# A change to a kernel

A Trainium2 kernel in raw Bass. Each change is traced through the code before it is run; then its result is given, and at the end why.

## The inputs

From the reference program:

~~~python
kernel_name = 'mk_sandwich_d1_jaxref_r4_2019e7'
~~~

The reference program's inputs, by name, type and shape:

~~~text
L0_attn_x: float32 [4, 1024, 512]
L0_attn_w_qkv: float32 [1536, 512]
L0_attn_b_qkv: float32 [1536]
L0_attn_w_out: float32 [512, 512]
L0_attn_b_out: float32 [512]
L0_ffn_router_weight: float32 [8, 512]
L0_ffn_gate_up_proj: float32 [8, 704, 512]
L0_ffn_down_proj: float32 [8, 512, 352]
L0_ffn_sh_gate_w: float32 [1408, 512]
L0_ffn_sh_up_w: float32 [1408, 512]
L0_ffn_sh_down_w: float32 [512, 1408]
L0_ffn_shared_gate_w: float32 [1, 512]
~~~

## The kernel

This version passes the check below. Parts that the changes do not touch are left out, as marked.

~~~python
import itertools
import math
from contextlib import ExitStack
import numpy as np
import concourse.bass as bass
from concourse import mybir
ALU = mybir.AluOpType
ACT = mybir.ActivationFunctionType
F32 = mybir.dt.float32
F32R = mybir.dt.float32r
I32 = mybir.dt.int32
AX = mybir.AxisListType
P = 128
D = 512
KT = D // P
HEADS, HD = 16, 32
GH = P // HD
G = HEADS // GH
TOK = 512
NC = TOK // P
NB = 8
SEQ = 1024
NCH = NB * NC
E, I_MOE, I_SH = 8, 352, 1408
NT = I_SH // P
NF = NB * NT
R = E + 1
EPS = 1e-5
RSQRT_GUESS = float(0x5F3759DF)
UNIT = 768
WGU, WDN = 2, 3
RAW = 3
NW = 16
WAS = 4
WAR = 2 * KT
RWW = (KT - 1) * R + P
GT = 256
NG = (2 * NB * TOK + E * (GT - 1)) // GT
SUB = GT // P
NJ = NG * SUB
NZ = NG // 3
ZROWS = NJ * P // NZ
GU = 2 * I_MOE
DT = 3
DROWS = (P, P, I_MOE - 2 * P)
XG = 8
FW = 16
LEAD = 8
FINALS_FROM = 4
DX = D + 2
NY = 4
BEFORE = 7
INTERLEAVED = 62
PERIOD, FILL_FROM = 44, 60
F_MOE = BEFORE * NT
PLACES = {
# ... lines 57 to 59 left out
    "N1": (3.45, 4, 5.45, 6.45,),
    "T1": (5.2, 6.53, 7.2, 8.2,),
    "wa": (7.18, 7.36, 7.54, 7.72, 10.45, 10.01, 12.45, 13.45, 14.45, 15.45, 16.45, 17.3, 23.15, 23.3, 23.45, 23.6,),
    "QK": (10, 11, 12, 13.15, 14, 15, 16, 16.71,),
    "xr": (24, 24.3, 44.45, 44.67,),
    "Z": (16.22, 18.45, 20.6, 21.3, 25.39, 26.39, 28.54, 28.94, 33.94, 33.63, 36.79, 37.49, 42.17, 43.65, 45.1, 45.87,),
    "KT": (18, 27.12, 35.35, 42.87,),
    "S": (19, 20, 22, 23.75, 27.39, 27.94, 30.85, 30.94, 35.49, 36.49, 38.49, 39.49, 43.87, 44.87, 46.87, 47.87,),
    "V": (21.15, 21.85, 23.3, 23.85,),
    "IP": (21.6, 24.6, 29.39, 31.94, 37.79, 40.49, 46.32, 48.87,),
    "ST": (25, 32.94, 41.49, 49.87,),
    "OUT": (28.27, 35.39, 43.94, 50.87,),
    "LO": (36.6, 51,),
    "LN": (37.6, 53.57,),
    "L": (38.45, 53.52,),
    "LX": (39.23, 54.8,),
    "x1o": (41.23, 39.67, 54.3, 52.1,),
    "T2": (41.6, 42.6, 56, 56.74,),
    "xto": (58.7,),
    "R1": (57.21,),
    "R2": (58.88,),
    "SM1": (59.42,),
    "SM2": (60.46,),
    "SM3": (61.11,),
    "SM4": (61.47,),
    "CM": (63.97,),
    "RK": (64.43,),
    "sc": (61.09,),
    "PG": (66.45,),
# ... lines 89 to 91 left out
OPENING = {
# ... lines 93 to 109 left out
ARGS = {"Z": (NC, G), "S": (NC, G), "IP": (NC, 2)}
def attention_offsets(a):
    s = []
    for kind, places in PLACES.items():
        if a == 0:
            places = OPENING.get(kind, places)
        shape = ARGS.get(kind, (len(places),) if len(places) > 1 else ())
        for args, at in zip(itertools.product(*(range(n) for n in shape)), places):
            s.append((at, (kind, a, *args)))
    if a == 0:
        for i in range(NZ):
            s.append((20 + 8 * (i // G) + i % G, ("zf", a, i)))
    return s
# ... lines 123 to 142 left out
def ffn_last(n):
    return [("HH", n), ("HL", n)] + ffn_down(n)
def ffn_down(n):
    f, t = divmod(n, NT)
    out = [("DN", n)]
    if t == NT - 1:
        for c in range(NC):
            out += [("EV", f, c), ("sho", f, c)]
    return out
# ... lines 152 to 155 left out
    def split(kind, n):
        if g + 1 < NG and live:
            out.append((kind, g + 1, n))
# ... lines 159 to 170 left out
        out += [("GU", j, 2), ("GU", j, 3), ("MS", j)]
    if j:
        out += [("MD", j - 1), ("yo", j - 1)]
        if j - 1 + XG < NJ:
            out += [("xg", j - 1 + XG)]
    for n in ((2, 3) if s == 0 else (1, 2)):
        split("WG" if s == 0 else "WD", n)
    if live:
        if s == 0 and g + 3 < NG:
            out += [("rgu", g + 3)]
        if s == 1 and g + 2 < NG:
            out += [("rdn", g + 2)]
    return out
def final_chunk(q):
    return [("FX", q), ("fo", q)]
PASSES = {"T1": 2, "QK": 12, "V": 12, "KT": 2, "S": 4, "IP": 6, "ST": 4, "OUT": 12, "T2": 2, "R1": 12, "R2": 2, "RK": 1,
          "GA": 12, "UP": 12, "DN": 12}
def passes(pieces):
    return sum(PASSES.get(p[0], 0) for p in pieces)
def schedule():
    seq = []
    placed = sorted(((PERIOD * a + at, piece) for a in range(NB) for at, piece in attention_offsets(a)),
                    key=lambda x: x[0])
    parts = [p for n in range(INTERLEAVED) for p in ffn_parts(n)]
    total = sum(max(1, passes([p])) for at, p in placed if at >= FILL_FROM) + sum(passes(p) for p in parts)
    given, filled = 0, 0
    for at, piece in placed:
        if at >= FILL_FROM:
            if not given:
                seq += [("raw", u) for u in range(RAW)]
                for half in range(2):
# ... lines 202 to 254 left out
PIECES = schedule()
PARTS = {"N1A": "V", "N1B": "V", "N1": "A", "W": "AV", "T1": "PAV", "QK": "PA", "V": "PV", "KT": "PV", "Z": "A", "S": "PV",
         "IP": "PAV", "ST": "PV", "OUT": "PV", "LO": "V", "LN": "A", "L": "V", "LX": "A", "T2": "PAV", "R1": "PA", "R2": "PV",
         "SM1": "AV", "SM2": "V", "SM3": "V", "SM4": "V", "CM": "V", "RK": "PV", "PG": "V",
         "SPL": "AV", "GA": "P", "UP": "P", "SI": "AV", "HH": "A", "HL": "V", "DN": "P", "EV": "A",
         "WG": "AV", "WD": "AV", "GU": "P", "HT": "PAV", "XT": "PAV", "MS": "AV", "MD": "PA",
# ... lines 261 to 263 left out
ORDER = {e: [p for p in PIECES if e in PARTS[p[0]]] for e in "PAVSG"}
PLACE = {e: {p: i + 1 for i, p in enumerate(ORDER[e])} for e in "PAV"}
BANKED = [p for p in ORDER["P"] if p[0] in
          ("T1", "QK", "V", "KT", "S", "IP", "ST", "OUT", "T2", "R1", "R2", "RK")]
ALONE = sum(p in BANKED for p in ORDER["P"][:ORDER["P"].index(("GA", 0))])
BANK = {p: i % 8 if i < ALONE else 6 + i % 2 for i, p in enumerate(BANKED)}
def bank_before(piece):
    i = BANKED.index(piece)
    return next((p for p in reversed(BANKED[:i]) if BANK[p] == BANK[piece]), None)
def last_alone(bank):
    return next(p for p in reversed(BANKED[:ALONE]) if BANK[p] == bank)
def done(engine, *piece):
    return PLACE[engine][piece]
R_THR = 0
R_LE = R_THR + 16
R_GIDX = R_LE + E * E
R_PCOL = R_GIDX + NG
R_TRI = R_PCOL + 1
R_W = R_TRI + P
def build(nc, x, w_att, w_ffn, w_gu, w_dn, w_router, b_qk, b_v, b_out, t_mask, t_dq, t_dk, t_lam, t_blk, t_ident,
          t_rank, t_newton, t_route, t_ids, out):
    x_d = x.rearrange("(b c p) d -> b c p d", b=NB, c=NC)
    out_d = out.rearrange("(n p) d -> n p d", p=P)
    xt_d = nc.dram_tensor("xt_scratch", [NB, 2, P, KT * TOK], F32, kind="Internal").ap()
    acc_d = nc.dram_tensor("ffn_out", [NB * TOK + GT, D], F32, kind="Internal").ap()
    ws_d = nc.dram_tensor("att_w_split", [NW, 2, P, D], F32, kind="Internal").ap()
    xs_d = nc.dram_tensor("x1_normed_by_expert", [NJ * P, DX], F32, kind="Internal").ap()
    wgu_d = w_gu.rearrange("e p n -> (e p) n")
    wdn_d = w_dn.rearrange("e p n -> (e p) n")
    with ExitStack() as ctx:
        def sb(name, shape, dt=F32, scope=ctx):
            return scope.enter_context(nc.sbuf_tensor(name, [P] + shape, dt))
        def sem(name):
            return ctx.enter_context(nc.semaphore(name))
        ident = sb("identity", [P])
        newton = sb("newton", [4])
        rank = sb("rank", [E])
        route = sb("route", [R_W])
        ones = sb("ones", [P])
        oh = [sb(f"one_hot{k}", [NCH, E]) for k in range(2)]
# ... lines 304 to 316 left out
        shs = sb("shared_staged", [2, D])
        def ffn_small(scope, tag):
            hid = sb("hidden" + tag, [TOK], scope=scope)
            return (hid, hid, sb("hidden_hi" + tag, [TOK], F32R, scope=scope),
                    sb("hidden_lo" + tag, [TOK], F32R, scope=scope))
        phase1 = ExitStack()
        small1 = ffn_small(phase1, "")
        mask = sb("decay_mask", [HEADS, P], scope=phase1)
        dq = sb("decay_q", [G, P], scope=phase1)
        dk = sb("decay_k", [D], scope=phase1)
        lam = sb("state_decay", [G], scope=phase1)
        blk = sb("own_block", [P], scope=phase1)
        bqk = sb("bias_qk", [8], scope=phase1)
        bv = sb("bias_v", [D], scope=phase1)
        bo = sb("bias_out", [D], scope=phase1)
        rw_hi = sb("router_hi", [RWW], F32R, scope=phase1)
        rw_lo = sb("router_lo", [RWW], F32R, scope=phase1)
        wa_hi = sb("att_w_hi", [WAS, D], F32R, scope=phase1)
        wa_lo = sb("att_w_lo", [WAS, D], F32R, scope=phase1)
        xin = sb("x_in", [NC, D], scope=phase1)
        nst = sb("x_stats", [NC, 6], scope=phase1)
        nmv = sb("x_mean_var", [NC, 2], scope=phase1)
        nvs = sb("x_var_scaled", [4, NC], scope=phase1)
        nrstd, nrtmp = sb("x_rstd", [NC], scope=phase1), sb("x_rstd_tmp", [NC], scope=phase1)
        nshift = sb("x_shift", [NC], scope=phase1)
        pst, pmv = sb("pair_stats", [2, 6], scope=phase1), sb("pair_mean_var", [2, 2], scope=phase1)
        pvs, prtmp = sb("pair_var_scaled", [4, 2], scope=phase1), sb("pair_rstd_tmp", [2], scope=phase1)
        orstd, oshift = sb("projected_rstd", [2], scope=phase1), sb("projected_shift", [2], scope=phase1)
        lrstd, lshift = sb("x1_rstd", [2], scope=phase1), sb("x1_shift", [2], scope=phase1)
        xn2 = sb("x1_normed", [NC, DX], scope=phase1)
        xa_hi = sb("x_normedT_hi", [KT, TOK], F32R, scope=phase1)
        xa_lo = sb("x_normedT_lo", [KT, TOK], F32R, scope=phase1)
        xs_hi = sb("xT_staged_hi", [KT, TOK], F32R, scope=phase1)
        xs_lo = sb("xT_staged_lo", [KT, TOK], F32R, scope=phase1)
        qT = sb("qT", [G, TOK], scope=phase1)
        kT = sb("kT", [G, TOK], scope=phase1)
# ... lines 353 to 362 left out
        x1 = sb("x1", [2, D], scope=phase1)
        lgT = state_new[:, :, :].rearrange("p g d -> p (g d)")
        lg = sb("logits", [NC, R], scope=phase1)
        sm = {n: sb("router_" + n, [NC, w], scope=phase1) for n, w in [
            ("max", 1), ("d", E), ("e", E), ("z", 1), ("sum", 1), ("rcp", 1), ("p", E), ("m1", 1), ("m2", 1),
            ("oh", E), ("key", E), ("km", 1), ("s", 1), ("rs", 1)]}
        chosen = sb("chosen", [NC, E], scope=phase1)
        before = sb("chosen_before", [NC + 1, E], scope=phase1)
        posE = sb("pos_by_expert", [NC, E], scope=phase1)
        posT = sb("pos_masked", [2, NC, E], scope=phase1)
        cnt, pages, new, cum, page_end, page_base, away, fresh, had, had_end = (sb(n, [E], scope=phase1) for n in (
            "count", "pages", "pages_new", "pages_cum", "page_end", "page_base", "page_away", "page_fresh", "pages_had",
            "pages_had_end"))
        total = sb("pages_total", [1], scope=phase1)
        owner, owner_new, later = (sb(n, [NG], scope=phase1) for n in ("page_owner", "page_owner_new", "page_later"))
        above = sb("count_above", [E, 16], scope=phase1)
        upto_new = sb("pages_new_upto", [E, E], scope=phase1)
        past = sb("page_past", [NG, E], scope=phase1)
        rw_raw = xn2[:, 1, 0:RWW]
        unused_row = [xn2[:, 2 + i, :] for i in range(SUB)]
        raw_flat = raw[:, :, :].rearrange("p r u -> p (r u)")
        def wa_raw(u):
            i = u % WAR
            if i < KT:
                return raw_flat[:, i * D:(i + 1) * D]
            return (shs if i < KT + 2 else o)[:, i % 2, :]
        phase1.close()
        phase2 = ExitStack()
        sgm = sb("moe_silu", [2, I_MOE], scope=phase2)
        hidm = sb("moe_hidden", [2, I_MOE], scope=phase2)
        ht_hi = sb("moe_hT_hi", [DT, P], F32R, scope=phase2)
        ht_lo = sb("moe_hT_lo", [DT, P], F32R, scope=phase2)
        y = sb("moe_y", [NY, D], scope=phase2)
        xg = sb("moe_x", [XG, DX], scope=phase2)
# ... lines 397 to 414 left out
        ps = ctx.enter_context(nc.psum_tensor("banks", [P, 8, D], F32))
# ... lines 416 to 419 left out
        mxt, mht = ps[:, 6, :], ps[:, 7, 0:DT * P]
        const_in, late_in = sem("const_in"), sem("late_const_in")
        const_v, const_a, const_p = sem("const_v"), sem("const_a"), sem("const_p")
        p_piece, a_piece, v_piece = sem("pe_piece"), sem("act_piece"), sem("dve_piece")
        v_step = sem("dve_step")
# ... lines 425 to 443 left out
        N_CONST, N_LATE = 3, 11
        def small(n):
            return small1 if n < F_MOE else small3
        def pool_piece(pool, kind, *args):
# ... lines 448 to 463 left out
            elif kind == "xto":
                a, = args
                pool.wait_ge(v_piece, done("V", "T2", a, NC - 1))
                pool.dma_start(out=xt_d[a, 0], in_=xs_hi[:, :, :].rearrange("p k t -> p (k t)").bitcast(F32)).then_inc(xt_out, 16)
                pool.dma_start(out=xt_d[a, 1], in_=xs_lo[:, :, :].rearrange("p k t -> p (k t)").bitcast(F32)).then_inc(xt_out, 16)
            elif kind == "sc":
                a, = args
                pool.wait_ge(v_piece, max(done("V", "RK", a), done("V", "SM4", a)))
                if a == 0:
                    pool.wait_ge(xs_zero, 16 * SUB * NZ)
                for k in range(2):
                    for c in range(NC):
                        pool.indirect_dma_start(
                            out=xs_d[:, :], out_offset=bass.IndirectOffsetOnAxis(ap=posi[:, NC * a + c, k:k + 1], axis=0),
                            in_=xn2[:, c, :], in_offset=None).then_inc(xs_out[c], 16)
                    if k == 0:
                        for c in range(NC):
                            pool.wait_ge(xs_out[c], 32 * a + 16)
                        pool.tensor_copy(xn2[:, :, D], cw2[:, :]).then_inc(second_weight, 1)
                        pool.wait_ge(second_weight, a + 1)
            elif kind == "sho":
# ... lines 485 to 526 left out
        def last_use(a, u):
            if u < 0:
                a, u = a - 1, u + NW
            return ("QK", a, u) if u < 8 else ("V" if u < 12 else "OUT", a, NC - 1)
        def w_landed(a, u):
            return 32 * ((a - 1) * (NW // WAS) + u // WAS + 1)
        def sp_piece(sp, kind, *args):
            if kind == "xin":
                a, c = args
                if a:
                    sp.wait_ge(p_piece, done("P", "T1", a - 1, c))
                sp.dma_start(out=xin[:, c, :], in_=x_d[a, c]).then_inc(x_in[c], 16)
            elif kind == "xr":
# ... lines 540 to 598 left out
        def fin_in_count(q):
            return 16 * (q // FW + 1)
        def three(pe, out_ap, l_hi, l_lo, r_hi, r_lo, start, stop):
            pe.matmul(out_ap, l_hi, r_hi, start=start, stop=False)
            pe.matmul(out_ap, l_hi, r_lo, start=False, stop=False)
            return pe.matmul(out_ap, l_lo, r_hi, start=False, stop=stop)
        def bank_of(piece):
            return ps[:, BANK[piece], :]
        def pe_evicted(pe, old):
            if "A" in PARTS[old[0]]:
                pe.wait_ge(a_piece, done("A", *old))
            if "V" in PARTS[old[0]]:
                pe.wait_ge(v_piece, done("V", *old))
        def pe_bank(pe, piece):
            old = bank_before(piece)
            if old:
                pe_evicted(pe, old)
            return bank_of(piece)
        def pe_attention(pe, piece):
            kind, a, *args = piece
            b = pe_bank(pe, piece)
            if kind in ("T1", "T2"):
                c, = args
                pe.wait_ge(a_piece, done("A", "N1", a, c) if kind == "T1" else done("A", "LX", a, c // 2))
                normed = xn2[:, c, 0:D] if kind == "T2" else xin[:, c, :]
                for k in range(KT):
                    mm = pe.transpose(b[:, k * P:(k + 1) * P], normed[:, k * P:(k + 1) * P], ident[:, :])
            elif kind == "QK":
# ... lines 627 to 631 left out
                if m == 0:
                    pe.wait_ge(v_piece, done("V", "T1", a, NC - 1))
                for k in range(KT):
                    ks = slice(k * P, (k + 1) * P)
                    mm = three(pe, b, wa_hi[:, m % WAS, ks], wa_lo[:, m % WAS, ks], xa_hi[:, k, :], xa_lo[:, k, :],
                               k == 0, k == KT - 1)
            elif kind == "V":
                c, = args
                cs = slice(c * P, (c + 1) * P)
                if c == 0:
                    if a:
# ... lines 643 to 646 left out
                for k in range(KT):
                    mm = three(pe, b, xa_hi[:, k, cs], xa_lo[:, k, cs], wa_hi[:, k, :], wa_lo[:, k, :],
                               k == 0, k == KT - 1)
            elif kind == "KT":
                c, = args
                if c == 0:
                    pe.wait_ge(a_piece, done("A", "QK", a, 7))
                for g in range(G):
                    mm = pe.transpose(b[:, g * P:(g + 1) * P], kT[:, g, c * P:(c + 1) * P], ident[:, :])
            elif kind == "S":
                c, g = args
                pe.wait_ge(a_piece, done("A", "Z", a, c, g))
                mm = pe.matmul(b, kT[:, g, c * P:(c + 1) * P], qz[:, g % 2].rearrange("p h t -> p (h t)"),
                               start=True, stop=True)
            elif kind == "IP":
                c, half = args
                pe.wait_ge(v_piece, max(done("V", "S", a, c, 2 * half + 1), done("V", "V", a, c), done("V", "KT", a, c)))
                for gl in range(2):
                    g = 2 * half + gl
                    cols = slice(gl * P, (gl + 1) * P)
                    pe.matmul(b[:, cols], state[:, g, :], qd[:, g, :], start=(gl == 0), stop=False,
                              skip_group_check=True)
                    for j in range(GH):
                        r = slice(j * HD, (j + 1) * HD)
                        mm = pe.matmul(b[r, cols], v[:, c, g * P + j * HD:g * P + (j + 1) * HD],
                                       probs[:, g % 2, j, :], start=False, stop=(gl == 1), skip_group_check=True)
            elif kind == "ST":
                c, = args
                for g in range(G):
                    gs = slice(g * P, (g + 1) * P)
                    mm = pe.matmul(b[:, gs], kd[:, gs], v[:, c, gs], start=True, stop=True)
            elif kind == "OUT":
                c, = args
                if c == 0:
                    if a:
                        for k in range(KT):
                            pe.wait_ge(wa_in[k], w_landed(a, 12 + k))
                    else:
                        pe.wait_ge(v_piece, done("V", "W", a, 15))
                pe.wait_ge(v_piece, done("V", "IP", a, c, 1))
                for k in range(KT):
                    mm = three(pe, b, oT_hi[:, k, :], oT_lo[:, k, :], wa_hi[:, k, :], wa_lo[:, k, :],
                               k == 0, k == KT - 1)
            elif kind == "R1":
                pe.wait_ge(v_piece, done("V", "T2", a, NC - 1))
                for k in range(KT):
                    ks = slice(k * R, k * R + P)
                    mm = three(pe, b, rw_hi[:, ks], rw_lo[:, ks], xs_hi[:, k, :], xs_lo[:, k, :],
                               k == 0, k == KT - 1)
            elif kind == "R2":
                pe.wait_ge(a_piece, done("A", "R1", a))
                for c in range(NC):
                    mm = pe.matmul(b[:, c * R:(c + 1) * R], lgT[0:R, c * P:(c + 1) * P], ident[0:R, 0:R],
                                   start=True, stop=True)
            elif kind == "RK":
                pe.wait_ge(v_piece, done("V", "CM", a))
                pe.matmul(b[:, 0:(NC + 1) * E], ones[:, :], before[:, :, :].rearrange("p c e -> p (c e)"),
                          start=True, stop=False)
                mm = pe.matmul(b[:, 0:NC * E], route[:, R_TRI:R_TRI + P], chosen[:, :, :].rearrange("p c e -> p (c e)"),
                               start=False, stop=True)
            mm.then_inc(p_piece, 1)
        def pe_ffn(pe, kind, n):
            f, t = divmod(n, NT)
            if kind in ("GA", "UP"):
                if kind == "GA":
                    pe.wait_ge(v_piece, done("V", "SPL", n, 1))
                    if n:
                        pe.wait_ge(a_piece, done("A", "SI", n - 1))
# ... lines 715 to 722 left out
                for k in range(KT):
                    ks = slice(part * D + k * P, part * D + (k + 1) * P)
                    if kind == "GA" and t == 0:
                        pe.wait_ge(xt_in[k], 32 * (f + 1))
                    mm = three(pe, dst, wgu_hi[:, n % WGU, ks], wgu_lo[:, n % WGU, ks],
                               xt_hi[:, k, :], xt_lo[:, k, :], k == 0, k == KT - 1)
            else:
# ... lines 730 to 733 left out
                for c in range(NC):
                    cs = slice(c * P, (c + 1) * P)
                    if n == 0:
                        pe_evicted(pe, last_alone(c))
                    elif t == 0:
                        pe.wait_ge(a_piece, done("A", "EV", f - 1, c))
                    mm = three(pe, acc[:, c, :], h_hi[:, cs], h_lo[:, cs], wdn_hi[:, n % WDN, :], wdn_lo[:, n % WDN, :],
                               t == 0, t == NT - 1)
            mm.then_inc(p_piece, 1)
        def pe_moe(pe, kind, j, *args):
            g = j // SUB
# ... lines 745 to 775 left out
            elif kind == "MD":
# ... lines 777 to 782 left out
                for i, rows in enumerate(DROWS):
                    mm = three(pe, mout[j % 2], ht_hi[0:rows, i, :], ht_lo[0:rows, i, :], dn_hi[0:rows, g % 2, i, :],
                               dn_lo[0:rows, g % 2, i, :], i == 0, i == DT - 1)
            mm.then_inc(p_piece, 1)
        def chunked(b):
            return b.rearrange("p (k t) -> p k t", t=P)
        def act_attention(act, piece):
# ... lines 790 to 793 left out
            if kind in ("T1", "T2"):
                c, = args
                if a and c == 0:
                    act.wait_ge(p_piece, done("P", *(("V", a - 1, NC - 1) if kind == "T1" else ("R1", a - 1))))
                    if kind == "T2":
                        act.wait_ge(xt_out, 32 * a)
                op = act.copy((xa_hi if kind == "T1" else xs_hi)[:, :, c * P:(c + 1) * P], chunked(b))
            elif kind == "N1":
                c, = args
# ... lines 803 to 811 left out
            elif kind == "LX":
# ... lines 813 to 817 left out
                for i in range(2):
                    if a:
                        act.wait_ge(xs_out[2 * h + i], 32 * a)
                    op = act.activation(xn2[:, 2 * h + i, 0:D], x1[:, i, :], ACT.Identity, bias=lshift[:, i:i + 1],
                                        scale=lrstd[:, i:i + 1])
            elif kind == "W":
                u, = args
                act.wait_ge(wr_in[u % WAR], 16 * (u // WAR + 1))
                if u >= WAS:
                    act.wait_ge(p_piece, done("P", *last_use(a, u - WAS)))
                    act.wait_ge(ws_out[u % WAS], 32 * (u // WAS))
                op = act.copy(wa_hi[:, u % WAS, :], wa_raw(u))
            elif kind == "QK":
                m, = args
                dst = qT if m < G else kT
# ... lines 833 to 836 left out
            elif kind == "Z":
                c, g = args
                if (c, g) == (0, 0):
                    act.wait_ge(a_piece, done("A", "QK", a, G - 1))
                if 4 * c + g >= 2:
                    act.wait_ge(p_piece, done("P", "S", a, *divmod(4 * c + g - 2, G)))
                for j in range(GH):
                    r = slice(j * HD, (j + 1) * HD)
                    op = act.copy(qz[r, g % 2, j, :], qT[r, g, c * P:(c + 1) * P])
            elif kind == "IP":
                c, half = args
                if half == 0 and c > 0:
                    act.wait_ge(p_piece, done("P", "OUT", a, c - 1))
                elif half == 0 and a:
                    act.wait_ge(p_piece, done("P", "OUT", a - 1, NC - 1))
                op = act.copy(oT_hi[:, 2 * half:2 * half + 2, :], chunked(b[:, 0:2 * P]))
            elif kind == "R1":
                op = act.copy(lgT[0:R, :], b[0:R, :])
            elif kind == "SM1":
                act.wait_ge(v_piece, done("V", "SM1", a))
                act.activation(sm["z"][:, :, :], lg[:, :, E:R], ACT.Exp, scale=-1.0)
                op = act.activation(sm["e"][:, :, :], sm["d"][:, :, :], ACT.Exp)
            op.then_inc(a_piece, 1)
        def act_ffn(act, kind, n, *args):
            sg, hid, h_hi, h_lo = small(n)
            if kind == "SPL":
                half, = args
                u = 2 * n + half
                act.wait_ge(raw_in[u % RAW], 16 * (u // RAW + 1))
                if n >= WGU:
                    act.wait_ge(p_piece, done("P", "UP", n - WGU))
                if half:
                    if n >= WDN:
                        act.wait_ge(p_piece, done("P", "DN", n - WDN))
                    act.copy(wgu_hi[:, n % WGU, UNIT:], raw[:, u % RAW, 0:2 * D - UNIT])
                    op = act.copy(wdn_hi[:, n % WDN, :], raw[:, u % RAW, 2 * D - UNIT:])
                else:
                    op = act.copy(wgu_hi[:, n % WGU, 0:UNIT], raw[:, u % RAW, :])
            elif kind == "SI":
                act.wait_ge(p_piece, done("P", "GA", n))
# ... lines 877 to 879 left out
            elif kind == "HH":
                act.wait_ge(v_piece, done("V", "SI", n))
                if n:
                    act.wait_ge(p_piece, done("P", "DN", n - 1))
                op = act.copy(h_hi[:, :], hid[:, :])
            op.then_inc(a_piece, 1)
        def act_evict(act, f, c):
            q = NC * f + c
            act.wait_ge(p_piece, done("P", "DN", f * NT + NT - 1))
            if q >= 2:
                act.wait_ge(sh_out[c % 2], 16 * (q // 2))
            act.wait_ge(v_piece, done("V", "SM4", f))
            act.activation(shs[:, c % 2, :], acc[:, c, :], ACT.Copy, scale=sig[:, q:q + 1]).then_inc(a_piece, 1)
        def act_moe(act, kind, i, *args):
            if kind == "WG":
                k, = args
                act.wait_ge(rgu_in[i % 2], 16 * (i // 2 + 1))
                if i >= 2:
                    act.wait_ge(p_piece, done("P", "GU", SUB * (i - 1) - 1, k))
                op = act.copy(gu_hi[:, i % 2, k, :], rgu[:, i % 2, k * GU:(k + 1) * GU])
            elif kind == "WD":
                k, = args
                act.wait_ge(rdn_in, 16 * (i + 1))
                if i >= 2:
                    act.wait_ge(p_piece, done("P", "MD", SUB * (i - 1) - 1))
                op = act.copy(dn_hi[:, i % 2, k, :], rdn[:, k * D:(k + 1) * D])
            elif kind == "XT":
                act.wait_ge(p_piece, done("P", "XT", i))
                if i >= 2:
                    act.wait_ge(p_piece, done("P", "GU", i - 2, KT - 1))
                op = act.copy(mx_hi[:, i % 2, :, :], chunked(mxt))
            elif kind == "HT":
                act.wait_ge(p_piece, done("P", "HT", i))
# ... lines 913 to 926 left out
        def act_final(act, q):
            b, c = divmod(q, NC)
            act.wait_ge(v_piece, done("V", "FR", b))
            act.activation(fsh[:, q, :], fsh[:, q, :], ACT.Identity, bias=fshift[:, b % 2, c:c + 1],
                           scale=frstd[:, b % 2, c:c + 1]).then_inc(a_piece, 1)
        steps = [0]
        def chain(ve, op):
            steps[0] += 1
            op.then_inc(v_step, 1)
            ve.wait_ge(v_step, steps[0])
# ... lines 937 to 950 left out
        def normalisers(ve, mean_var, n, vs, y_, t, shift):
            rsqrt(ve, mean_var[:, :, 1], n, vs, y_, t)
            return ve.scalar_tensor_tensor(out=shift, in0=mean_var[:, :, 0], scalar=-1.0, in1=y_, op0=ALU.mult,
                                           op1=ALU.mult)
        def pair_stats(ve, src):
            for i in range(2):
                op = ve.bn_stats(pst[:, i, :], src[:, i, :])
            chain(ve, op)
            for i in range(2):
                op = ve.bn_aggr(pmv[:, i, :], pst[:, i, :])
            chain(ve, op)
        def wide(t):
            return t.to_broadcast([P, NC, E])
        def first_of_largest(ve, src, largest, onehot):
            chain(ve, ve.tensor_reduce(sm[largest][:, :, :], sm[src][:, :, :], AX.X, ALU.max))
            chain(ve, ve.tensor_tensor(sm["oh"][:, :, :], sm[src][:, :, :], wide(sm[largest][:, :, :]), ALU.is_equal))
            chain(ve, ve.tensor_tensor(sm["key"][:, :, :], sm["oh"][:, :, :],
                                       rank[:, :].unsqueeze(1).to_broadcast([P, NC, E]), ALU.mult))
            chain(ve, ve.tensor_reduce(sm["km"][:, :, :], sm["key"][:, :, :], AX.X, ALU.max))
            return ve.tensor_tensor(onehot, sm["key"][:, :, :], wide(sm["km"][:, :, :]), ALU.is_equal)
        def dve_attention(ve, piece):
# ... lines 972 to 999 left out
            elif kind == "V":
                if a:
                    ve.wait_ge(p_piece, done("P", "ST", a - 1, args[0]))
                op = ve.tensor_tensor(v[:, args[0], :], b, bv[:, :], ALU.add)
            elif kind == "KT":
                c, = args
                if c == 0:
                    if a % (SEQ // TOK) == 0:
                        ve.memset(state[:, :, :], 0.0)
                    ve.wait_ge(a_piece, done("A", "QK", a, G - 1))
                ve.tensor_tensor(qd[:, :, :], qT[:, :, c * P:(c + 1) * P], dq[:, :, :], ALU.mult)
                op = ve.tensor_tensor(kd[:, :], b, dk[:, :], ALU.mult)
# ... lines 1012 to 1028 left out
            elif kind == "LO":
                h, = args
                ve.wait_ge(v_piece, done("V", "OUT", a, 2 * h + 1))
                pair_stats(ve, o)
                op = normalisers(ve, pmv, 2, pvs[:, :, :], orstd[:, :], prtmp[:, :], oshift[:, :])
# ... lines 1034 to 1047 left out
            elif kind == "SM1":
                ve.wait_ge(v_piece, done("V", "R2", a))
                l8 = lg[:, :, 0:E]
                chain(ve, ve.tensor_reduce(sm["max"][:, :, :], l8, AX.X, ALU.max))
# ... lines 1052 to 1113 left out
            elif kind == "PG":
                gidx = route[:, R_GIDX:R_GIDX + NG]
                pcol = route[:, R_PCOL:R_PCOL + 1]
                ve.wait_ge(v_piece, done("V", "RK", a))
                ve.tensor_scalar(later[:, :], gidx, total[:, 0:1], None, ALU.is_ge)
                ve.tensor_tensor(past[:, :, :], gidx.unsqueeze(2).to_broadcast([P, NG, E]),
# ... lines 1120 to 1135 left out
        def dve_ffn(ve, kind, n, *args):
# ... lines 1137 to 1154 left out
            elif kind == "HL":
                ve.wait_ge(a_piece, done("A", "HH", n))
                op = ve.tensor_tensor(h_lo[:, :], hid[:, :], h_hi[:, :].bitcast(F32), ALU.subtract)
            op.then_inc(v_piece, 1)
        def dve_moe(ve, kind, i, *args):
            ve.wait_ge(a_piece, done("A", kind, i, *args))
            if kind == "WG":
                k, = args
                op = ve.tensor_tensor(gu_lo[:, i % 2, k, :], rgu[:, i % 2, k * GU:(k + 1) * GU],
                                      gu_hi[:, i % 2, k, :].bitcast(F32), ALU.subtract)
            elif kind == "WD":
                k, = args
                op = ve.tensor_tensor(dn_lo[:, i % 2, k, :], rdn[:, k * D:(k + 1) * D], dn_hi[:, i % 2, k, :].bitcast(F32),
                                      ALU.subtract)
            elif kind == "XT":
                op = ve.tensor_tensor(mx_lo[:, i % 2, :, :], chunked(mxt), mx_hi[:, i % 2, :, :].bitcast(F32), ALU.subtract)
            elif kind == "HT":
                op = ve.tensor_tensor(ht_lo[:, :, :], chunked(mht), ht_hi[:, :, :].bitcast(F32), ALU.subtract)
            elif kind == "MS":
                if i >= 2:
# ... lines 1175 to 1196 left out
        block = ctx.enter_context(nc.Block())
        ATT = ("N1A", "N1B", "N1", "W", "T1", "QK", "V", "KT", "Z", "S", "IP", "ST", "OUT", "LO", "LN", "L", "LX", "T2", "R1", "R2",
               "SM1", "SM2", "SM3", "SM4", "CM", "RK", "PG")
        FFN = ("SPL", "GA", "UP", "SI", "HH", "HL", "DN")
        MOE = ("WG", "WD", "GU", "HT", "XT", "MS", "MD")
        @block.sync
        def _(sp):
            for p in ORDER["S"]:
                sp_piece(sp, *p)
            for i in range(FW):
                sp.wait_ge(out_stored[i], 16 * (NCH // FW))
        @block.gpsimd
        def _(pool):
            for i in range(SUB):
                pool.memset(unused_row[i], 0.0).then_inc(const_p, 1)
            pool.dma_start(out=rw_raw, in_=w_router).then_inc(late_in, 16)
            pool.dma_start(out=bv[:, :], in_=b_v.partition_broadcast(P)).then_inc(late_in, 16)
            pool.dma_start(out=bo[:, :], in_=b_out.partition_broadcast(P)).then_inc(late_in, 16)
            for dst, src in ((mask, t_mask), (dq, t_dq), (dk, t_dk), (lam, t_lam), (blk, t_blk), (rank, t_rank),
                             (route, t_route), (ids, t_ids)):
                pool.dma_start(out=dst[tuple([slice(None)] * len(dst.shape))], in_=src).then_inc(late_in, 16)
            for p in ORDER["G"]:
                pool_piece(pool, *p)
        @block.tensor
        def _(pe):
            pe.wait_ge(const_in, 16 * N_CONST)
            for p in ORDER["P"]:
                if p == ("R1", 0):
                    pe.wait_ge(const_v, 8)
                    pe.wait_ge(const_a, 1)
                if p[0] in ATT:
                    pe_attention(pe, p)
                elif p[0] in FFN:
                    pe_ffn(pe, *p)
                else:
                    pe_moe(pe, *p)
        @block.scalar
        def _(act):
            for dst, src in ((newton, t_newton), (ident, t_ident), (bqk, b_qk)):
                act.dma_start(out=dst[:, :], in_=src).then_inc(const_in, 16)
            act.wait_ge(const_v, 7)
            for p in ORDER["A"]:
                if p == ("QK", 0, 0):
                    act.wait_ge(const_in, 16 * N_CONST)
                elif p == ("LN", 0, 0):
                    act.wait_ge(late_in, 16 * N_LATE)
                    act.copy(rw_hi[:, :], rw_raw).then_inc(const_a, 1)
                if p[0] in ATT:
                    act_attention(act, p)
                elif p[0] in FFN:
                    act_ffn(act, *p)
                elif p[0] in MOE:
                    act_moe(act, *p)
                elif p[0] == "EV":
                    act_evict(act, *p[1:])
                else:
                    act_final(act, *p[1:])
        @block.vector
        def _(ve):
            ve.memset(qz[:, :, :, :], 0.0).then_inc(const_v, 1)
            ve.memset(state[:, :, :], 0.0).then_inc(const_v, 1)
            ve.memset(ones[:, :], 1.0).then_inc(const_v, 1)
            for t in (had, had_end, total, owner):
                ve.memset(t[:, :], 0.0).then_inc(const_v, 1)
            late = next(p for p in ORDER["V"] if p[0] in ("V", "KT"))
            for p in ORDER["V"]:
                if p == ("N1B", 0):
                    ve.wait_ge(const_in, 16 * N_CONST)
                elif p == late:
                    ve.wait_ge(late_in, 16 * N_LATE)
                    ve.wait_ge(const_p, SUB)
                    for i in range(SUB):
                        ve.tensor_copy(unused_row[i][:, D + 1:DX].bitcast(I32), ids[:, NCH + i:NCH + i + 1]).then_inc(unused_id, 1)
                elif p == ("L", 0, 0):
                    ve.wait_ge(const_a, 1)
                    ve.tensor_tensor(rw_lo[:, :], rw_raw, rw_hi[:, :].bitcast(F32), ALU.subtract).then_inc(const_v, 1)
                if p[0] in ATT:
                    dve_attention(ve, p)
                elif p[0] in FFN:
                    dve_ffn(ve, *p)
                elif p[0] in MOE:
                    dve_moe(ve, *p)
                else:
                    dve_final(ve, *p)
def decay_tables():
    start = 2.0 ** (-2.0 ** (-(math.log2(HEADS) - 3)))
    slope = np.array([start ** (i + 1) for i in range(HEADS)], np.float32).astype(np.float64)
    pos = np.arange(P)
    diff = pos[None, :] - pos[:, None]
    mask = np.where(diff >= 0, np.exp(-slope[:, None, None] * np.maximum(diff, 0)), 0.0)
    head = np.arange(D) // HD
    dq = np.exp(-slope[head][:, None] * (pos + 1))
    dk = np.exp(-slope[head][None, :] * (P - 1 - pos)[:, None])
    own = (pos[:, None] // HD == pos[None, :] // HD).astype(np.float64)
    lam = np.ascontiguousarray(np.exp(-slope * P)[head].reshape(G, P).T)
    f = np.float32
    return {
        "mask": np.ascontiguousarray(mask.transpose(1, 0, 2)).astype(f),
        "dq": np.ascontiguousarray(dq.reshape(G, P, P).transpose(1, 0, 2)).astype(f),
        "dk": dk.astype(f),
        "lam": lam.astype(f),
        "blk": own.astype(f),
        "ident": np.eye(P, dtype=f),
        "rank": np.tile(np.arange(E, 0, -1, dtype=f), (P, 1)),
        "newton": np.tile(np.array([64, -64, -16, -4], f), (P, 1)),
    }
def route_table():
    f = np.float32
    t = np.zeros((P, R_W), f)
    e, p, g = np.arange(E), np.arange(P), np.arange(NG)
    t[:, R_THR:R_THR + 16] = GT * np.arange(16)
    t[:, R_LE:R_LE + E * E] = (e[None, :] <= e[:, None]).reshape(-1)
    t[:, R_GIDX:R_GIDX + NG] = GT * g
    t[:, R_PCOL] = p
    t[:, R_TRI:R_TRI + P] = p[:, None] < p[None, :]
    return t
def kernel(L0_attn_x, L0_attn_w_qkv, L0_attn_b_qkv, L0_attn_w_out, L0_attn_b_out, L0_ffn_router_weight,
           L0_ffn_gate_up_proj, L0_ffn_down_proj, L0_ffn_sh_gate_w, L0_ffn_sh_up_w, L0_ffn_sh_down_w,
           L0_ffn_shared_gate_w):
    import concourse.bacc as bacc
    from concourse.bass_utils import run_bass_kernel_spmd
    A = np.asarray
    x = A(L0_attn_x)
    wT = A(L0_attn_w_qkv).T
    qk = wT[:, :2 * D].reshape(KT, P, 8, P).transpose(2, 1, 0, 3).reshape(8, P, D)
    w_att = np.concatenate([qk, wT[:, 2 * D:].reshape(KT, P, D), A(L0_attn_w_out).T.reshape(KT, P, D)], 0)
    def stationary(w):
        return w.reshape(NT, P, KT, P).transpose(0, 3, 2, 1).reshape(NT, P, D)
    w_ffn = np.concatenate([stationary(A(L0_ffn_sh_gate_w)), stationary(A(L0_ffn_sh_up_w)),
                            A(L0_ffn_sh_down_w).T.reshape(NT, P, D)], 2)
    w_ffn = w_ffn.reshape(NT, P, 2, UNIT).transpose(0, 2, 1, 3)
    gu = A(L0_ffn_gate_up_proj)
    w_gu = gu.transpose(0, 2, 1).reshape(E, KT, P, GU).transpose(0, 2, 1, 3).reshape(E, P, KT * GU)
    w_dn = np.zeros((E, DT * P, D), gu.dtype)
    w_dn[:, :I_MOE] = A(L0_ffn_down_proj).transpose(0, 2, 1)
    w_dn = w_dn.reshape(E, DT, P, D).transpose(0, 2, 1, 3).reshape(E, P, DT * D)
    rw = np.concatenate([A(L0_ffn_router_weight), A(L0_ffn_shared_gate_w)], 0)
    w_router = np.zeros((P, RWW), rw.dtype)
    w_router[:, :KT * R] = rw.T.reshape(KT, P, R).transpose(1, 0, 2).reshape(P, KT * R)
    b = A(L0_attn_b_qkv)
    t = decay_tables()
    arrays = {
        "x": x.reshape(-1, D), "w_att": w_att, "w_ffn": w_ffn, "w_gu": w_gu, "w_dn": w_dn, "w_router": w_router,
        "b_qk": b[:2 * D].reshape(8, P).T, "b_v": b[2 * D:], "b_out": A(L0_attn_b_out),
        "t_mask": t["mask"], "t_dq": t["dq"], "t_dk": t["dk"], "t_lam": t["lam"], "t_blk": t["blk"],
        "t_ident": t["ident"], "t_rank": t["rank"], "t_newton": t["newton"], "t_route": route_table(), "t_ids": (np.arange(P)[:, None] + P * np.arange(NCH + SUB)[None, :]).astype(np.int32),
    }
    arrays = {n: np.ascontiguousarray(a) for n, a in arrays.items()}
    nc = bacc.Bacc("TRN2", target_bir_lowering=False, num_devices=1)
    args = {n: nc.dram_tensor(n, list(a.shape), mybir.dt.from_np(a.dtype), kind="ExternalInput").ap()
            for n, a in arrays.items()}
    out = nc.dram_tensor("out", [NB * TOK, D], F32, kind="ExternalOutput").ap()
    build(nc, **args, out=out)
    r = run_bass_kernel_spmd(nc, [arrays], core_ids=[0])
    return r.results[0]["out"].reshape(x.shape)
~~~

## The check

Each version is built for the chip and then run in the instruction-level simulator with its race detector on. The run must end, and the outputs must be finite and agree with the reference within bounds. A version can fail by a data race, a semaphore race, a deadlock, NaN or inf, wrong values, a read of memory that it has not written, or a refusal by the build. The simulator fills memory that was never written with NaN and refuses most reads of bytes that still belong to an earlier tile. The race detector takes semaphore waits and drains, with what follows from them, as order. Queue order serves between TensorE's matmuls and transposes, except in the row-tile case below; on another engine it does not order a compute instruction's write after an earlier compute instruction's read, whatever the distance. It also counts as data races, when nothing orders them, two engines on one PSUM bank and 32-partition quadrant, reads included; two matmuls from different row tiles of one tiling mode into one bank and quadrant; and two Pool instructions in which different Q7 cores both read or both write the same 16 partitions, the cores being counted from each operand's start partition. A wait on an engine's compute instruction covers its earlier compute instructions. Most reads of SBUF or PSUM bytes last written under another tensor's name are refused, padding included.

## Change 1, to the kernel above

~~~diff
--- before.py
+++ after.py
@@ -33,7 +33,8 @@
 NW = 16
 WAS = 4
 WAR = 2 * KT
-RWW = (KT - 1) * R + P
+RWW = KT * R
+RWPAD = P - 2 * R
 GT = 256
 NG = (2 * NB * TOK + E * (GT - 1)) // GT
 SUB = GT // P
@@ -279,7 +280,8 @@
 R_GIDX = R_LE + E * E
 R_PCOL = R_GIDX + NG
 R_TRI = R_PCOL + 1
-R_W = R_TRI + P
+R_SUM = R_TRI + P
+R_W = R_SUM + R
 def build(nc, x, w_att, w_ffn, w_gu, w_dn, w_router, b_qk, b_v, b_out, t_mask, t_dq, t_dk, t_lam, t_blk, t_ident,
           t_rank, t_newton, t_route, t_ids, out):
     x_d = x.rearrange("(b c p) d -> b c p d", b=NB, c=NC)
@@ -329,8 +331,8 @@
         bqk = sb("bias_qk", [8], scope=phase1)
         bv = sb("bias_v", [D], scope=phase1)
         bo = sb("bias_out", [D], scope=phase1)
-        rw_hi = sb("router_hi", [RWW], F32R, scope=phase1)
-        rw_lo = sb("router_lo", [RWW], F32R, scope=phase1)
+        rw = sb("router_hi_lo", [KT * 2 * R + RWPAD], F32R, scope=phase1)
+        rw_halves = rw[:, 0:KT * 2 * R].rearrange("p (k h r) -> p k h r", h=2, r=R)
         wa_hi = sb("att_w_hi", [WAS, D], F32R, scope=phase1)
         wa_lo = sb("att_w_lo", [WAS, D], F32R, scope=phase1)
         xin = sb("x_in", [NC, D], scope=phase1)
@@ -378,7 +380,7 @@
         above = sb("count_above", [E, 16], scope=phase1)
         upto_new = sb("pages_new_upto", [E, E], scope=phase1)
         past = sb("page_past", [NG, E], scope=phase1)
-        rw_raw = xn2[:, 1, 0:RWW]
+        rw_raw = xn2[:, 1, 0:RWW].rearrange("p (k r) -> p k r", r=R)
         unused_row = [xn2[:, 2 + i, :] for i in range(SUB)]
         raw_flat = raw[:, :, :].rearrange("p r u -> p (r u)")
         def wa_raw(u):
@@ -690,13 +692,14 @@
             elif kind == "R1":
                 pe.wait_ge(v_piece, done("V", "T2", a, NC - 1))
                 for k in range(KT):
-                    ks = slice(k * R, k * R + P)
-                    mm = three(pe, b, rw_hi[:, ks], rw_lo[:, ks], xs_hi[:, k, :], xs_lo[:, k, :],
-                               k == 0, k == KT - 1)
+                    both = rw[:, k * 2 * R:k * 2 * R + P]
+                    pe.matmul(b, both, xs_hi[:, k, :], start=k == 0, stop=False)
+                    mm = pe.matmul(b, both, xs_lo[:, k, :], start=False, stop=k == KT - 1)
             elif kind == "R2":
                 pe.wait_ge(a_piece, done("A", "R1", a))
                 for c in range(NC):
-                    mm = pe.matmul(b[:, c * R:(c + 1) * R], lgT[0:R, c * P:(c + 1) * P], ident[0:R, 0:R],
+                    mm = pe.matmul(b[:, c * R:(c + 1) * R], lgT[0:2 * R, c * P:(c + 1) * P],
+                                   route[0:2 * R, R_SUM:R_SUM + R],
                                    start=True, stop=True)
             elif kind == "RK":
                 pe.wait_ge(v_piece, done("V", "CM", a))
@@ -851,7 +854,7 @@
                     act.wait_ge(p_piece, done("P", "OUT", a - 1, NC - 1))
                 op = act.copy(oT_hi[:, 2 * half:2 * half + 2, :], chunked(b[:, 0:2 * P]))
             elif kind == "R1":
-                op = act.copy(lgT[0:R, :], b[0:R, :])
+                op = act.copy(lgT[0:2 * R, :], b[0:2 * R, :])
             elif kind == "SM1":
                 act.wait_ge(v_piece, done("V", "SM1", a))
                 act.activation(sm["z"][:, :, :], lg[:, :, E:R], ACT.Exp, scale=-1.0)
@@ -1209,7 +1212,7 @@
         def _(pool):
             for i in range(SUB):
                 pool.memset(unused_row[i], 0.0).then_inc(const_p, 1)
-            pool.dma_start(out=rw_raw, in_=w_router).then_inc(late_in, 16)
+            pool.dma_start(out=xn2[:, 1, 0:RWW + RWPAD], in_=w_router).then_inc(late_in, 16)
             pool.dma_start(out=bv[:, :], in_=b_v.partition_broadcast(P)).then_inc(late_in, 16)
             pool.dma_start(out=bo[:, :], in_=b_out.partition_broadcast(P)).then_inc(late_in, 16)
             for dst, src in ((mask, t_mask), (dq, t_dq), (dk, t_dk), (lam, t_lam), (blk, t_blk), (rank, t_rank),
@@ -1240,7 +1243,8 @@
                     act.wait_ge(const_in, 16 * N_CONST)
                 elif p == ("LN", 0, 0):
                     act.wait_ge(late_in, 16 * N_LATE)
-                    act.copy(rw_hi[:, :], rw_raw).then_inc(const_a, 1)
+                    act.copy(rw[:, KT * 2 * R:], xn2[:, 1, RWW:RWW + RWPAD])
+                    act.copy(rw_halves[:, :, 0, :], rw_raw).then_inc(const_a, 1)
                 if p[0] in ATT:
                     act_attention(act, p)
                 elif p[0] in FFN:
@@ -1269,7 +1273,7 @@
                         ve.tensor_copy(unused_row[i][:, D + 1:DX].bitcast(I32), ids[:, NCH + i:NCH + i + 1]).then_inc(unused_id, 1)
                 elif p == ("L", 0, 0):
                     ve.wait_ge(const_a, 1)
-                    ve.tensor_tensor(rw_lo[:, :], rw_raw, rw_hi[:, :].bitcast(F32), ALU.subtract).then_inc(const_v, 1)
+                    ve.tensor_tensor(rw_halves[:, :, 1, :], rw_raw, rw_halves[:, :, 0, :].bitcast(F32), ALU.subtract).then_inc(const_v, 1)
                 if p[0] in ATT:
                     dve_attention(ve, p)
                 elif p[0] in FFN:
@@ -1309,6 +1313,8 @@
     t[:, R_GIDX:R_GIDX + NG] = GT * g
     t[:, R_PCOL] = p
     t[:, R_TRI:R_TRI + P] = p[:, None] < p[None, :]
+    for h in range(2):
+        t[h * R:(h + 1) * R, R_SUM:R_SUM + R] = np.eye(R)
     return t
 def kernel(L0_attn_x, L0_attn_w_qkv, L0_attn_b_qkv, L0_attn_w_out, L0_attn_b_out, L0_ffn_router_weight,
            L0_ffn_gate_up_proj, L0_ffn_down_proj, L0_ffn_sh_gate_w, L0_ffn_sh_up_w, L0_ffn_sh_down_w,
@@ -1331,8 +1337,8 @@
     w_dn[:, :I_MOE] = A(L0_ffn_down_proj).transpose(0, 2, 1)
     w_dn = w_dn.reshape(E, DT, P, D).transpose(0, 2, 1, 3).reshape(E, P, DT * D)
     rw = np.concatenate([A(L0_ffn_router_weight), A(L0_ffn_shared_gate_w)], 0)
-    w_router = np.zeros((P, RWW), rw.dtype)
-    w_router[:, :KT * R] = rw.T.reshape(KT, P, R).transpose(1, 0, 2).reshape(P, KT * R)
+    w_router = np.zeros((P, RWW + RWPAD), rw.dtype)
+    w_router[:, :RWW] = rw.T.reshape(KT, P, R).transpose(1, 0, 2).reshape(P, RWW)
     b = A(L0_attn_b_qkv)
     t = decay_tables()
     arrays = {
~~~

### Trace

1. The diff, hunk by hunk.
 - `RWW` goes from 155 to KT*R = 36; new `RWPAD` = 128-18 = 110.
 - `R_SUM` is appended to the route table; `R_W` grows by 9 columns.
 - `rw_hi` and `rw_lo` (155 columns each) become `rw` of 72+110 = 182 columns, with the view `rw_halves`.
 - `rw_raw` becomes a (k r) view of 36 columns of `xn2` row 1.
 - R1 on PE: two matmuls per k instead of three, on the same bank.
 - R2 on PE: 18 contraction rows, moving operand from `route`.
 - R1 on ACT: copies 18 rows to `lgT`.
 - Pool: the DMA fills 146 columns of `xn2` row 1.
 - ACT before LN(0,0): a pad copy, then the hi copy.
 - DVE before L(0,0): the lo subtract into `rw_halves`.
 - Host: sum table and `w_router` of width 146.

2. Stationary slices. `both = rw[:, k * 2 * R:k * 2 * R + P]`. k=0 reads 0..127, k=1 reads 18..145, k=3 reads 54..181. The last index is 181 of 182, so all are in bounds. Block k holds hi at 18k..18k+8 and lo at 18k+9..18k+17, by the order "(k h r)".

3. Is every column written before PE reads it? Hi: `act.copy(rw_halves[:, :, 0, :], rw_raw)`. Lo: the DVE subtract into `rw_halves[:, :, 1, :]`. Together they cover 0..71. The pad, 72..181, comes from `act.copy(rw[:, KT * 2 * R:], xn2[:, 1, RWW:RWW + RWPAD])`, 110 columns to 110 columns. Its source is columns 36..145, which the Pool DMA fills from the host's zeros. `xn2` rows have DX = 514 columns, so 146 fit. All bytes of `rw` have been written under its own name.

4. Order of those writes. ACT waits `late_in` at 16*11. The count of late DMAs is `w_router`, bv, bo and eight tables, which is 11. The zeroed `unused_row` is `xn2` rows 2 and 3, not row 1. The pad copy carries no increment; does PE see it? PE waits `const_v` 8 and `const_a` 1 before R1(0), and `const_a` comes from the hi copy after the pad copy on the same engine. A wait on an engine's compute instruction covers its earlier compute instructions, so the pad is ordered. `const_v` is 3+4 memsets plus the lo subtract, 8 as before. DVE waits `const_a` before reading the hi half. Closed.

5. Write after read on `xn2` row 1. LX(0,0) on ACT writes `xn2[:, 1, 0:D]`, over the source of the pad copy. Queue order on ACT does not serve here. The LX waits at lines 813 to 817 are left out. The printed chain is that DVE waits `const_a`, does the lo subtract, and then runs L(0,0). LX needs `lshift` and `lrstd` from L, so any wait on L carries the pad read and the lo read together. The pad copy stands before the old hi copy, which needed that same protection for columns 0..154; the new reads reach only column 145, so the range has shrunk. No new exposure is visible.

6. Shapes of the preparation. `rw_raw` is [128,4,9]; `rw_halves[:, :, 0, :]` is [128,4,9] with steps 18 and 1. The subtract has both inputs and the output at [128,4,9], all in SBUF from partition 0, so the start-quadrant hazard the Trainium skill describes for two-input VectorE instructions does not arise. The bitcast is between 4-byte types and needs no change of steps. The subtract reads hi and writes lo: disjoint bytes within `rw`.

7. R1 arithmetic. Each k runs `both` against `xs_hi`, then `xs_lo`. The first has start at k=0, the last has stop at k=3; eight matmuls form one group over [128,512] fp32, one bank. Output row r in 0..8 is hi·(xs_hi+xs_lo); row 9+r is lo·(xs_hi+xs_lo). Rows 18..127 hold products of later blocks or zero pad, finite and unused. Stationary and moving are both F32R. One `mm.then_inc(p_piece, 1)` remains, so `PLACE` is undisturbed.

8. ACT R1 and `lgT`. `act.copy(lgT[0:2 * R, :], b[0:2 * R, :])` touches partitions 0..17, the same 32-partition quadrant and bank as the old 0..8. `lgT` is a view of `state_new`, F32 of 512 columns. Could rows 9..17 collide with a state update? `dve_attention`'s ST lines are left out, but `state_new` is G=4 by 128 columns and a state update over it spans the decay tables' 128 partitions, so any order needed for rows 9..17 was needed for rows 0..8 too. The access is the same instruction at the same place with more rows.

9. R2. `lgT[0:2 * R, c * P:(c + 1) * P]` is 18×128; `route[0:2 * R, R_SUM:R_SUM + R]` is 18×9. The output is [128,9] at columns 9c, up to 36. Both operands start at partition 0 and both are F32. K=18 takes a 32-row strip just as K=9 did, so the row-tile situation is unchanged. The table is `np.eye(R)` in rows 0..8 and again in rows 9..17, so the output is the row r plus row 9+r sum: full hi/lo product, including the lo·lo term the old code dropped. Values get no worse.

10. Is `route` loaded when R2(0) reads it? It is one of the 11 late DMAs. ACT passed `late_in` 176 before the hi copy, and PE passed `const_a` 1 before R1(0), which precedes R2(0) on PE. The order follows. The identity had that order from `const_in`; the replacement is not missing one.

11. Host side. `w_router[:, :RWW]` takes [128,36] from `reshape(KT, P, R).transpose(1, 0, 2)`, column 9k+r, matching "(k r)". The DMA destination [128,146] matches the [128,146] source. `R_W` on host and in `sb("route", [R_W])` are the same name. RK's `R_TRI` slice is unmoved.

12. Space. Phase 1 falls by 1240-728 = 512 bytes; `route` grows by 36 bytes. Phase-1 buffers after `rw` shift against phase-2 buffers that reuse the bytes. Does some phase-2 first write rely on a particular overlap? Those waits lie partly in left-out lines (`sp_piece`, `act_moe`). The shift is half a KiB among buffers of several KiB; it is a residual uncertainty rather than a finding.

13. Neighbours and leftovers. `rw_hi` and `rw_lo` are no longer named in any printed line. The local `rw` in `kernel` is a separate scope from the one in `build`. `PASSES["R1"]` stays 12 and only affects placement, so the piece order is the same.

14. Weighing. The riskiest new access is PE's read of the pad columns 72..181, written by an ACT copy without an increment; it closes at `pe.wait_ge(const_a, 1)`, which the later hi copy raises. R2's new read of `route` closes through the same wait. The left-over risk is the shifted overlap between phases in unprinted lines. The forecast is that the version passes.

Verdict before the run: it passes the check (chance of passing: 90 in 100).

### Result

The version passed the check. It also gave the right result on a Trainium2 chip.

## Why change 1 passed

A near version read memory that it had not written, or went out of bounds:

~~~text
RuntimeError: Attempt to read data for sbuf tensor router_hi_lo (id: 38) accessed memory that's partially uninitialized
~~~

From that version to this one:

~~~diff
--- before.py
+++ after.py
@@ -35,4 +35,5 @@
 WAR = 2 * KT
 RWW = KT * R
+RWPAD = P - 2 * R
 GT = 256
 NG = (2 * NB * TOK + E * (GT - 1)) // GT
@@ -184,5 +185,5 @@
 def final_chunk(q):
     return [("FX", q), ("fo", q)]
-PASSES = {"T1": 2, "QK": 12, "V": 12, "KT": 2, "S": 4, "IP": 6, "ST": 4, "OUT": 12, "T2": 2, "R1": 8, "R2": 2, "RK": 1,
+PASSES = {"T1": 2, "QK": 12, "V": 12, "KT": 2, "S": 4, "IP": 6, "ST": 4, "OUT": 12, "T2": 2, "R1": 12, "R2": 2, "RK": 1,
           "GA": 12, "UP": 12, "DN": 12}
 def passes(pieces):
@@ -331,5 +332,5 @@
         bv = sb("bias_v", [D], scope=phase1)
         bo = sb("bias_out", [D], scope=phase1)
-        rw = sb("router_hi_lo", [(KT - 1) * 2 * R + P], F32R, scope=phase1)
+        rw = sb("router_hi_lo", [KT * 2 * R + RWPAD], F32R, scope=phase1)
         rw_halves = rw[:, 0:KT * 2 * R].rearrange("p (k h r) -> p k h r", h=2, r=R)
         wa_hi = sb("att_w_hi", [WAS, D], F32R, scope=phase1)
@@ -1212,5 +1213,5 @@
             for i in range(SUB):
                 pool.memset(unused_row[i], 0.0).then_inc(const_p, 1)
-            pool.dma_start(out=xn2[:, 1, 0:RWW], in_=w_router).then_inc(late_in, 16)
+            pool.dma_start(out=xn2[:, 1, 0:RWW + RWPAD], in_=w_router).then_inc(late_in, 16)
             pool.dma_start(out=bv[:, :], in_=b_v.partition_broadcast(P)).then_inc(late_in, 16)
             pool.dma_start(out=bo[:, :], in_=b_out.partition_broadcast(P)).then_inc(late_in, 16)
@@ -1243,4 +1244,5 @@
                 elif p == ("LN", 0, 0):
                     act.wait_ge(late_in, 16 * N_LATE)
+                    act.copy(rw[:, KT * 2 * R:], xn2[:, 1, RWW:RWW + RWPAD])
                     act.copy(rw_halves[:, :, 0, :], rw_raw).then_inc(const_a, 1)
                 if p[0] in ATT:
@@ -1336,5 +1338,6 @@
     w_dn = w_dn.reshape(E, DT, P, D).transpose(0, 2, 1, 3).reshape(E, P, DT * D)
     rw = np.concatenate([A(L0_ffn_router_weight), A(L0_ffn_shared_gate_w)], 0)
-    w_router = rw.T.reshape(KT, P, R).transpose(1, 0, 2).reshape(P, KT * R)
+    w_router = np.zeros((P, RWW + RWPAD), rw.dtype)
+    w_router[:, :RWW] = rw.T.reshape(KT, P, R).transpose(1, 0, 2).reshape(P, RWW)
     b = A(L0_attn_b_qkv)
     t = decay_tables()
~~~

The weakest place is the operand `both = rw[:, k * 2 * R:k * 2 * R + P]`, which always takes 128 columns while hi and lo fill only `KT * 2 * R` = 72. The four slices reach columns 0..127, 18..145, 36..163 and 54..181, so columns 72..181 (110, equal to `RWPAD`) need a writer. `act.copy(rw[:, KT * 2 * R:], xn2[:, 1, RWW:RWW + RWPAD])` writes them. Its source, columns 36..145, is filled by the widened Pool DMA from the zero-padded `w_router`. The following hi copy raises `const_a`. PE's `pe.wait_ge(const_a, 1)` covers the earlier pad copy too, by the check's rule for earlier instructions of an engine.

The near version had the same 182 columns in `router_hi_lo`, but no pad copy and no padded source. Its message names that tensor as "partially uninitialized". The likely reader is the first R1 slice, whose columns 72..127 had no writer.

The deciding rule comes from the message and the check: every byte a matmul operand reads must have been written, even when its result is unused. Pad columns reach only output rows from 18 up, and ACT copies `b[0:2 * R, :]`.

The trace in hindsight. The forecast was right. Step 3 decided it, with step 4 for the order: 72 plus 110 columns, a zeroed source of 146, and `const_a` raised after the pad copy. The near version's message names only the tensor `router_hi_lo`; that the unwritten bytes are columns 72..181 follows from its code, which lacks the pad copy. Steps 5, 8 and 12 rested partly on left-out lines: the LX waits, the state update behind `lgT`, and the reuse of phase-1 space. The pass settles those doubts for the check, and the chip run gave the right result.

To carry over. When a stationary operand keeps a full 128-column slice over a narrower packed table, recount the last slice's columns and find a writer, ordered before the matmul, for every padding column, even where the resulting output rows are never used.
